# A change to a kernel

A Trainium2 kernel in raw Bass. Each change is traced through the code before it is run; then its result is given, and at the end why.

## The inputs

The reference program's inputs, by name, type and shape:

~~~text
L0_attn_x: float32 [8, 512, 256]
L0_attn_Wq: float32 [256, 256]
L0_attn_Wk: float32 [256, 256]
L0_attn_Wv: float32 [256, 256]
L0_attn_Wb: float32 [256, 4]
L0_attn_conv_q: float32 [256, 1, 4]
L0_attn_conv_k: float32 [256, 1, 4]
L0_attn_conv_v: float32 [256, 1, 4]
L0_attn_g: float32 [64]
L0_attn_Wo: float32 [256, 256]
L0_ffn_centroids: float32 [8, 256]
L0_ffn_ln_g: float32 [8, 256]
L0_ffn_ln_b: float32 [8, 256]
L0_ffn_w1: float32 [8, 256, 1024]
L0_ffn_b1: float32 [8, 1024]
L0_ffn_w2: float32 [8, 1024, 256]
L0_ffn_b2: float32 [8, 256]
~~~

## The kernel

This version passes the check below. Parts that the changes do not touch are left out, as marked.

~~~python
import concourse.bass as bass
from concourse import mybir
from contextlib import ExitStack
P = 128
D = 256
B, L = 8, 512
T = B * L
NT = T // P
TB = L // P
NH, HD = 4, 64
C = 64
NC = L // C
KS = 4
E, F = 8, 1024
FC = F // P
NBLK = NT + E - 1
EPS = 1e-5
LEVELS = [2, 4, 8, 16, 32]
# ... lines 19 to 35 stand in the diff
PRM = {}
_at = 0
for _n, _w in (("taps", 6 * KS), ("ln_g", E * 2), ("ln_b", E * 2), ("b1", E * FC), ("g", 1), ("cw", 2 * (E + NH))):
# ... lines 39 to 41 left out
def block_kernel(nc, x, con, ids, prm, wqkv, wo, w1, w2, b2, out):
# ... lines 43 to 45 left out
    with ctx:
        def sb(name, shape, dt=fp32):
            return ctx.enter_context(nc.sbuf_tensor(name, shape, dt))
        def sem(name):
            return ctx.enter_context(nc.semaphore(name))
        ffn_rows = nc.dram_tensor("ffn_rows", (T, D), fp32, kind="Internal").ap()
        xn_cols = nc.dram_tensor("xn_cols", (2, P, T), fp32, kind="Internal").ap()
# ... lines 53 to 60 left out
        XX = sb("XX", [P, NT, D])
        CO = sb("CO", [P, CON_W])
        PR = sb("PR", [P, PRM_W])
        IDS = sb("IDS", [P, NT + NBLK], i32)
        WQKV = sb("WQKV", [P, 2, 3 * D])
        WOG = sb("WOG", [P, 2, D])
        B2 = sb("B2", [P, E, D])
        def con_(name, lo=0, n=None):
            a, w = CON[name]
            return CO[:, a + lo:a + lo + (w if n is None else n)]
# ... lines 71 to 84 stand in the diff
        BETA = sb("BETA", [P, NT, NH])
        SLOT = sb("SLOT", [P, NT], i32)
        EB = sb("EB", [P, 2, NBLK], i32)
        CUMB = sb("CUMB", [P, E], i32)
        IDX = sb("IDX", [P, NBLK], i32)
        XT = sb("XT", [P, 2, L])
        QKV = sb("QKV", [P, 6, L])
        KK = sb("KK", [P, TB, 3 * D])
        KTT = sb("KTT", [P, 4, L])
        RAW = [sb(f"RAW{i}", [P, KS - 1 + L]) for i in range(2)]
        SQ = sb("SQ", [P, 2, L])
# ... lines 96 to 99 left out
        QC = sb("QC", [P, 2, L])
        XY = sb("XY", [P, 2, L])
# ... lines 102 to 106 left out
        Y2 = sb("Y2", [P, 2, L])
        Q8 = [sb(f"Q8_{i}", [P, 2, NC, CORR]) for i in range(6)]
        A8 = sb("A8", [P, NC, CORR])
        PP = XY[:, :, :].rearrange("p a (c t) -> p a c t", t=P)
        KKf = KK[:, :, :].rearrange("p t c -> p (t c)")
# ... lines 112 to 118 stand in the diff
        HT = sb("HT", [P, FC, P])
        YO = sb("YO", [P, D])
        CUR = [sb(f"CUR{i}", [P, 1], i32) for i in range(2)]
        YT = [H[:, :, :].rearrange("p a b -> p (a b)").rearrange("p (t d) -> p t d", d=D),
              HT[:, :, :].rearrange("p a b -> p (a b)").rearrange("p (t d) -> p t d", d=D)]
        RT = [v[:, a, o:o + 256] for v in (Y2, YS) for a in range(2) for o in (0, 256)]
        RB = SQ[:, :, :].rearrange("p a b -> p (a b)")
# ... lines 126 to 159 stand in the diff
        s_rows_in = sem("rows_in")
# ... lines 161 to 169 stand in the diff
        s_gate_exp = sem("gate_exp")
        s_gates_ready = sem("gates_ready")
        s_counts = sem("counts")
        s_wog_ready = sem("wog_ready")
        s_base_ready = sem("base_ready")
        s_h_ps = sem("h_ps")
        s_xgt_ready = sem("xgt_ready")
# ... lines 177 to 184 stand in the diff
        s_k_rn = sem("k_rn")
        s_coef = sem("coef")
# ... lines 187 to 211 left out
        s_y_fixed = sem("y_fixed")
        s_ysq_ready = sem("ysq_ready")
        s_qsq_ready = sem("qsq_ready")
        s_ys_ready = sem("ys_ready")
# ... lines 216 to 227 stand in the diff
        s_t2_done = sem("t2_done")
        s_t2_read = sem("t2_read")
# ... lines 230 to 235 left out
        rows = "(t p) d -> p t d"
# ... lines 237 to 239 left out
            return v.rearrange("p (n c) -> p n c", c=2 * s)[:, :, half * s:half * s + s]
        def is_block(j):
# ... lines 242 to 298 stand in the diff
                         ).then_inc(s_ld_b2, 16)
            sp.wait_ge(s_slot_scattered, 16 * NT)
            sp.dma_start(IDX[:, :], slot_token.rearrange("(j p) a -> p (j a)", p=P),
                         allow_slow_non_contiguous=True).then_inc(s_idx_loaded, 16)
            for e in range(RING):
                sp.wait_ge(s_ld_w[e], 32)
                sp.sem_inc(s_w_ready, 1)
            sp.wait_ge(s_eblk_ready, 1)
            for e in range(RING, E):
                done = sp.value_load(CUMB[0:1, e - RING:e - RING + 1], min_val=0, max_val=NBLK)
                sp.wait_ge(s_finished, done + 1)
                sp.sem_inc(s_wait_carrier, 1)
                load_w(e)
                sp.wait_ge(s_ld_w[e], 32)
                sp.sem_inc(s_w_ready, 1)
            sp.wait_ge(s_y_out, 16 * NBLK)
            def fetch(g):
                if g >= 2:
                    sp.wait_ge(s_out_stored[g % 2], 16 * (g // 2))
# ... lines 318 to 321 left out
            for g in range(B):
                sp.wait_ge(s_summed, g + 1)
                sp.dma_start(out[g * L:(g + 1) * L, :].rearrange(rows, p=P), YT[g % 2]
                             ).then_inc(s_out_stored[g % 2], 16)
                if g + 2 < B:
                    fetch(g + 2)
            for h in range(2):
# ... lines 329 to 349 stand in the diff
                pool.indirect_dma_start(out=slot_token,
                                        out_offset=bass.IndirectOffsetOnAxis(ap=SLOT[:, t:t + 1], axis=0),
                                        in_=IDS[:, t:t + 1], in_offset=None).then_inc(s_slot_scattered, 16)
            def rows_of(j):
                pool.wait_ge(s_rows_in, 16 * j)
                pool.sem_inc(s_wait_carrier, 1)
                pool.tensor_copy(CUR[0][:, :], IDX[:, bass.ds(j, 1)]).then_inc(s_idx_cur[0], 1)
                pool.wait_ge(s_idx_cur[0], j + 1)
                pool.sem_inc(s_wait_carrier, 1)
                pool.wait_ge(s_xgt_ps, j)
                pool.sem_inc(s_wait_carrier, 1)
# ... lines 361 to 363 left out
            def put(j):
                pool.wait_ge(s_y_out, 16 * j)
                pool.sem_inc(s_wait_carrier, 1)
                pool.tensor_copy(CUR[1][:, :], IDX[:, bass.ds(j, 1)]).then_inc(s_idx_cur[1], 1)
                pool.wait_ge(s_idx_cur[1], j + 1)
                pool.sem_inc(s_wait_carrier, 1)
                pool.wait_ge(s_finished, j + 2)
                pool.sem_inc(s_wait_carrier, 1)
# ... lines 372 to 377 left out
            for h in range(2):
                pool.wait_ge(s_xn2_stored[h], 16 * (B // 2))
# ... lines 380 to 389 left out
            pool.wait_ge(s_y_out, 16 * NBLK)
        @block.vector
        def _(dve):
            n_chain = [0]
            def chain(ins):
# ... lines 395 to 442 stand in the diff
            te = [r.rearrange("p (t e) -> p t e", e=E) for r in RT]
            et = [r.rearrange("p (e t) -> p e t", e=E) for r in RT]
# ... lines 445 to 447 left out
            rank8 = con_("rank8").unsqueeze(1).to_broadcast([P, NT, E])
# ... lines 449 to 459 left out
            chain(dve.tensor_tensor_scan(RT[4], con_("not_first"), RT[3], 0.0, ALU.mult, ALU.add))
# ... lines 461 to 468 left out
            chain(dve.tensor_tensor(et[5], et[5], RSM[:, 2, :].unsqueeze(2).to_broadcast([P, E, NT]), ALU.add))
            chain(dve.tensor_tensor(te[6], PS[6][:, 0:256].rearrange("p (t e) -> p t e", e=E),
                                    RT[5].rearrange("p (e t) -> p t e", e=E), ALU.add))
            chain(dve.tensor_tensor(te[7], te[6], te[2], ALU.mult))
            chain(dve.tensor_reduce(SCR[:, 1, :], te[7], AX, ALU.add))
            dve.tensor_copy(SLOT[:, :], SCR[:, 1, :]).then_inc(s_slots_ready, 1)
            jb = RB[:, 0:NBLK * E].rearrange("p (j e) -> p j e", e=E)
            eb, e3, e6 = (RB[:, 512 + i * 64:512 + i * 64 + NBLK] for i in range(3))
            dve.tensor_copy(CUMB[:, :], RSM[:, 1, :]).then_inc(s_eblk_ready, 1)
            chain(dve.tensor_tensor(jb, con_("block_ids").rearrange("p (j e) -> p j e", e=E),
                                    RSM[:, 1, :].unsqueeze(1).to_broadcast([P, NBLK, E]), ALU.is_ge))
            chain(dve.tensor_reduce(eb, jb, AX, ALU.add))
            chain(dve.tensor_scalar(eb, eb, float(E - 1), None, ALU.min))
# ... lines 482 to 485 left out
            dve.tensor_tensor(EB[:, 1, :], eb, e3, ALU.add).then_inc(s_eblk_ready, 1)
            dve.wait_ge(s_ld_prm, 16)
            dve.wait_ge(s_ld_wo, 16)
            for k in range(2):
                dve.tensor_scalar(WOG[:, k, :], WOG[:, k, :], prm_("g"), None, ALU.mult).then_inc(s_wog_ready, 1)
            dve.sem_inc(s_finished, 1)
# ... lines 492 to 518 left out
            def finish(j):
# ... lines 520 to 522 left out
                dve.tensor_tensor(YO[:, :], PS[7][:, 0:D], B2[:, bass.ds(e, 1), :].rearrange("p a d -> p (a d)"),
                                  ALU.add).then_inc(s_finished, 1)
            def part(todo):
                for j, n in next(todo):
                    if n == 0 and is_block(j + 1):
                        rows_in(j + 1)
                    elif n == 1 and is_block(j - 1):
                        finish(j - 1)
                    elif n == 4 and is_block(j):
# ... lines 532 to 545 stand in the diff
                for h in range(2):
                    q8 = chunks(QKV[:, 4:6, :])[:, h, :, 0:CORR]
                    ins = dve.tensor_tensor(Q8[0][:, h], q8, q8, ALU.mult)
# ... lines 549 to 553 left out
            def back(b, more):
                f = b + 1
                first = isinstance(b, int) and b == 0
# ... lines 557 to 562 left out
                if first:
                    dve.wait_ge(s_xx_ready, B)
                    for h in range(2):
                        dve.wait_ge(s_xn2_stored[h], 16 * (B // 2))
                for p in range(2):
                    for t in (2 * p, 2 * p + 1):
                        dve.wait_ge(s_t1_done, 4 * b + t + 1)
                        ps = PS[(1, 3)[t % 2]]
# ... lines 571 to 626 left out
                dve.scalar_tensor_tensor(WV[:, :].rearrange("p (t c) -> p t c", c=P),
                                         XY[:, 1, :].rearrange("p (t c) -> p t c", c=P), 3.0,
                                         con_("minus_2i").unsqueeze(1).to_broadcast([P, TB, P]),
                                         ALU.mult, ALU.add).then_inc(s_tt_ready, 1)
# ... lines 631 to 634 left out
                for t in range(TB):
                    dve.wait_ge(s_wu_done, 4 * b + t + 1)
                    ps = PS[(3, 1)[t % 2]][:, :]
# ... lines 638 to 649 left out
                    dve.tensor_reduce(KWU[:, :, 2 * t:2 * t + 2], pp.rearrange("p c (n k) -> p c n k", n=2),
                                      AX, ALU.add).then_inc(s_kwu_ready, 1)
# ... lines 652 to 670 left out
                dve.tensor_tensor(Q8[5][:, :, :, :], WU8[:, 0:2], sd8, ALU.mult).then_inc(s_u8_b, 1)
# ... lines 672 to 683 left out
                ins.then_inc(s_y_fixed, 1)
# ... lines 685 to 688 left out
                dve.tensor_tensor(YS[:, :, :], YS[:, :, :], SQ[:, :, :], ALU.add).then_inc(s_ys_ready, 1)
# ... lines 690 to 693 left out
                for h in range(2):
                    dve.wait_ge(s_yn_r, 2 * b + h + 1)
                    dve.tensor_tensor(Y2[:, h, :], Y2[:, h, :], YS[:, h, :], ALU.mult).then_inc(s_o_ready, 1)
# ... lines 697 to 700 left out
                for u in range(2):
                    dve.wait_ge(s_wo_done, 2 * b + u + 1)
# ... lines 703 to 712 stand in the diff
            dve.wait_ge(s_eblk_ready, 3)
            dve.wait_ge(s_ld_b2, 16)
            back(0, True)
            with dve.Fori(1, B - 2) as b:
# ... lines 717 to 720 left out
        @block.scalar
# ... lines 722 to 731 stand in the diff
                n = 6 * f + m
# ... lines 733 to 800 stand in the diff
            act.activation(BETA[:, :, :], AB[:, :, E:E + NH], ACT.Exp, scale=-1.0).then_inc(s_gate_exp, 1)
            def hidden(j, h):
                act.wait_ge(s_h_ps, 2 * j + h + 1)
                if not (isinstance(j, int) and j == 0):
                    act.wait_ge(s_ht_ps, 2 * j + h - 1)
                act.activation(H[:, h, :], PS[4 + h][:, :], ACT.Copy).then_inc(s_h_act, 1)
            def relu(j):
# ... lines 808 to 810 left out
                for c in range(4):
                    ins = act.activation(HT[:, c, :], PS[6][:, c * P:(c + 1) * P], ACT.Relu,
                                         bias=PR[:, bass.ds(e * FC + (PRM["b1"][0] + c), 1)])
                ins.then_inc(s_ht_act, 1)
            def part(todo):
                for j, n in next(todo):
                    if n == 2 and is_block(j):
                        relu(j)
                    elif n == 3 and is_block(j + 1):
# ... lines 820 to 836 stand in the diff
                act.activation(RK[:, :, :], PS[0][:, 0:TB * NH].rearrange("p (t h) -> p t h", t=TB), ACT.Ln
                               ).then_inc(s_k_ln, 1)
                act.wait_ge(s_u8_a, f)
                act.activation(Q8[0][:, :, :, :], PS[0][:, P:2 * P].rearrange("p (h n c) -> p h n c", h=2, n=NC),
                               ACT.Ln).then_inc(s_q8_ln, 1)
                act.wait_ge(s_k_ln, f + 1)
                act.wait_ge(s_t1_read, 4 * f)
                act.activation(CF[:, :, 0, :], RK[:, :, :], ACT.Exp, scale=-0.5).then_inc(s_k_rn, 1)
                act.wait_ge(s_q8_ln, f + 1)
                act.activation(Q8[2][:, :, :, :], Q8[0][:, :, :, :], ACT.Exp, scale=-0.5).then_inc(s_q8_r, 1)
                act.activation(Q8[3][:, :, :, :], Q8[0][:, :, :, :], ACT.Exp, scale=0.5).then_inc(s_q8_n, 1)
                act.wait_ge(s_silu_q, f + 1)
                act.activation(SQ[:, :, :], QKV[:, 4:6, :], ACT.Square, scale=EPS ** 0.5).then_inc(s_qsq_ready, 1)
            def back(b, more):
# ... lines 851 to 867 left out
                act.activation(XY[:, 0, :], PS[3][:, :], ACT.Copy).then_inc(s_xy_ready, 1)
# ... lines 869 to 892 left out
                act.wait_ge(s_y_fixed, b + 1)
                act.wait_ge(s_o_ready, 2 * b)
                act.activation(YS[:, :, :], Y2[:, :, :], ACT.Square, scale=HD ** -0.5).then_inc(s_ysq_ready, 1)
# ... lines 896 to 901 left out
                for h in range(2):
                    act.wait_ge(s_yn_done, 2 * b + h + 1)
                    act.activation(YS[:, h, :], PS[2 + h][:, :], ACT.Ln).then_inc(s_yn_ln, 1)
                    act.wait_ge(s_yn_ln, 2 * b + h + 1)
                    act.activation(YS[:, h, :], YS[:, h, :], ACT.Exp, scale=-0.5).then_inc(s_yn_r, 1)
                if more:
                    head(f)
                    if not (isinstance(b, int) and b == B - 2):
                        load_xt(f + 1)
                part(todo)
                part(todo)
# ... lines 913 to 926 stand in the diff
            with act.Fori(1, B - 2) as b:
                back(b, True)
            back(B - 2, True)
# ... lines 930 to 967 stand in the diff
                    pe.wait_ge(s_ht_dve, j - 1)
                for k in range(2):
                    ins = pe.transpose(PS[6][:, k * P:(k + 1) * P], XG[:, k * P:(k + 1) * P], ident)
# ... lines 971 to 1004 left out
            def part(todo):
                for j, n in next(todo):
# ... lines 1007 to 1011 left out
                    elif n == 1 and is_block(j - 1):
                        down(j - 1, 1)
                    elif n in (2, 4) and is_block(j):
# ... lines 1015 to 1032 stand in the diff
                pe.wait_ge(s_proj_read, 6 * f + 6)
                for t in range(TB):
                    for h in range(2):
                        pe.matmul(PS[0][:, t * NH + 2 * h:t * NH + 2 * h + 2], SQ[:, h, t * P:(t + 1) * P],
# ... lines 1037 to 1039 left out
            def back(b, more):
# ... lines 1041 to 1043 left out
                pe.wait_ge(s_silu_kv, b + 1)
# ... lines 1045 to 1130 left out
                pe.wait_ge(s_ys_ready, b + 1)
# ... lines 1132 to 1140 left out
                for u in range(2):
# ... lines 1142 to 1144 left out
                                            Y2[:, h, t * P:(t + 1) * P], WOG[:, h, :],
                                            start=(h == 0), stop=(h == 1))
# ... lines 1147 to 1163 stand in the diff
            back(0, True)
            with pe.Fori(1, B - 2) as b:
# ... lines 1166 to 1168 left out
def constants():
# ... lines 1170 to 1174 left out
    parts = {
# ... lines 1176 to 1178 left out
        "minus_2i": -2.0 * np.eye(P),
        "tril_rows": np.tile((np.arange(CORR)[None, :] <= np.arange(B)[:, None]).reshape(1, -1), (P, 1)),
        "earlier": (p < q),
        "rank8": np.tile(E - np.arange(E), (P, 1)),
# ... lines 1183 to 1189 stand in the diff
    parts["merge"] = np.concatenate([(p == q) | ((p // (2 * s) == q // (2 * s)) & (p % (2 * s) >= s)
                                                 & (q % (2 * s) < s)) for s in LEVELS], 1)
    out = np.zeros((P, CON_W), np.float32)
    for name, (at, w) in CON.items():
# ... lines 1194 to 1196 left out
def kernel(L0_attn_x, L0_attn_Wq, L0_attn_Wk, L0_attn_Wv, L0_attn_Wb, L0_attn_conv_q, L0_attn_conv_k,
# ... lines 1198 to 1203 left out
    con, ids = constants()
    by_part = lambda v, n: np.asarray(v).reshape(-1, n, P).transpose(2, 0, 1).reshape(P, -1)
    taps = np.concatenate([np.asarray(w).reshape(2, P, KS).transpose(1, 0, 2).reshape(P, 2 * KS)
                           for w in (L0_attn_conv_k, L0_attn_conv_v, L0_attn_conv_q)], 1)
    cw = np.concatenate([np.asarray(L0_ffn_centroids).T, np.asarray(L0_attn_Wb)], 1)
    prm = np.concatenate([taps, by_part(L0_ffn_ln_g, 2), by_part(L0_ffn_ln_b, 2), by_part(L0_ffn_b1, FC),
                          np.tile(np.asarray(L0_attn_g), 2).reshape(P, 1),
# ... lines 1211 to 1223 left out
~~~

## The check

Each version is built for the chip and then run in the instruction-level simulator with its race detector on. The run must end, and the outputs must be finite and agree with the reference within bounds. A version can fail by a data race, a semaphore race, a deadlock, NaN or inf, wrong values, a read of memory that it has not written, or a refusal by the build. The simulator fills memory that was never written with NaN and refuses most reads of bytes that still belong to an earlier tile.

## Change 1, to the kernel above

~~~diff
--- before.py
+++ after.py
@@ -19,17 +19,19 @@
 NL = len(LEVELS)
 CORR = B
 RING = 3
-SETS = 6
 SLOTS = 33
-FIRST_SETS, FIRST_SLOT = 4, 8
-SUM_SLOT = 24
+FIRST_PARTS = (0,) * 8 + (1,) * 20 + (2,) * 5
+LOOP_PARTS = (1,) * 10 + (0,) + (1,) * 10 + (0,) + (1,) * 10 + (0,)
+LAST_PARTS = (2,) * 10 + (1,) * 12 + (0,) * 11
+SUMS = (1,) * 7
+SETS = sum(LOOP_PARTS) // 6
+assert sum(FIRST_PARTS) + (B - 2) * sum(LOOP_PARTS) + sum(LAST_PARTS) == 6 * (NBLK + 1) + 2
 CON = {}
 _at = 0
 for _n, _w in (("ident", P), ("ones", P), ("head_ones", P),
                ("head_cols", 2), ("neg_upper", P), ("first_merge", P),
                ("merge", NL * P), ("minus_2i", P), ("tril_rows", B * CORR), ("earlier", P),
-               ("rank8", E), ("thresholds", E * NT), ("block_ids", NBLK * E), ("not_first", E * NT),
-               ("eps", 1), ("eps_sq", 1)):
+               ("rank8", E), ("thresholds", E * NT), ("block_ids", NBLK * E), ("not_first", E * NT)):
     CON[_n] = (_at, _w)
     _at += _w
 CON_W = _at
@@ -71,14 +73,15 @@
         def prm_(name, lo=0, n=None):
             a, w = PRM[name]
             return PR[:, a + lo:a + lo + (w if n is None else n)]
-        ident, ones, eps = con_("ident"), con_("ones"), con_("eps")
-        eps_sq = con_("eps_sq")
+        ident, ones = con_("ident"), con_("ones")
+        EPSC = sb("EPSC", [P, 2])
+        eps, eps_sq = EPSC[:, 0:1], EPSC[:, 1:2]
         def conv_of(m):
             return QKV[:, m, :] if m < 4 else QC[:, m - 4, :]
         CW = prm_("cw").rearrange("p (k n) -> p k n", k=2)
         ST = [sb(f"ST{h}", [P, TB, 6]) for h in range(2)]
         MV = [sb(f"MV{h}", [P, TB, 2]) for h in range(2)]
-        RS = sb("RS", [P, 4, NT])
+        RS = [sb(f"RS{h}", [P, 4, TB]) for h in range(2)]
         AB = sb("AB", [P, NT, E + NH])
         MX = sb("MX", [P, NT])
         ALPHA = sb("ALPHA", [P, NT])
@@ -112,7 +115,9 @@
         XN = [KKf[:, h * TB * D:(h + 1) * TB * D].rearrange("p (t d) -> p t d", d=D) for h in range(2)]
         XN2 = [KKf[:, 2 * TB * D:3 * TB * D].rearrange("p (t d) -> p t d", d=D),
                KTT[:, 0:2, :].rearrange("p c t -> p (c t)").rearrange("p (t d) -> p t d", d=D)]
-        XTA = [KTT[:, 2:4, :], QC[:, :, :]]
+        XTA = [KTT[:, 2:4, :], XY[:, :, :]]
+        def columns_of(g):
+            return XTA[g % 2] if g else XT[:, :, :]
         XG = sb("XG", [P, D])
         XGT = sb("XGT", [P, 2, P])
         H = sb("H", [P, 2, 512])
@@ -126,34 +131,36 @@
         RSM = sb("RSM", [P, 3, E])
         SCR = sb("SCR", [P, 2, NT])
         PS = [ctx.enter_context(nc.psum_tensor(f"PS{i}", [P, 512], fp32)) for i in range(8)]
-        s_ld_con = sem("ld_con")
+        s_ld_ident = sem("ld_ident")
         s_ld_x = [sem(f"ld_x{i}") for i in range(B)]
         s_ld_prm = sem("ld_prm")
+        s_ld_wqkv = sem("ld_wqkv")
+        s_ld_con = sem("ld_con")
         s_ld_ids = sem("ld_ids")
-        s_x_ready = sem("x_ready")
-        s_slot_filled = sem("slot_filled")
-        s_ld_wqkv = sem("ld_wqkv")
-        s_ld_wo = sem("ld_wo")
         s_xn2_ready = sem("xn2_ready")
-        s_wait_carrier = sem("wait_carrier")
         s_xn2_stored = [sem(f"xn2_stored{i}") for i in range(2)]
         s_xt_ready = sem("xt_ready")
         s_xt_stored = [sem(f"xt_stored{i}") for i in range(2)]
+        s_slot_filled = sem("slot_filled")
+        s_ld_wo = sem("ld_wo")
         s_ld_w = [sem(f"ld_w{i}") for i in range(E)]
-        s_xt_in = sem("xt_in")
         s_ld_b2 = sem("ld_b2")
         s_slot_scattered = sem("slot_scattered")
         s_idx_loaded = sem("idx_loaded")
         s_w_ready = sem("w_ready")
         s_eblk_ready = sem("eblk_ready")
         s_finished = sem("finished")
+        s_wait_carrier = sem("wait_carrier")
         s_y_out = sem("y_out")
         s_out_stored = [sem(f"out_stored{i}") for i in range(2)]
         s_yt_in = [sem(f"yt_in{i}") for i in range(2)]
         s_summed = sem("summed")
+        s_eps_set = sem("eps_set")
         s_pads_zeroed = sem("pads_zeroed")
         s_sd_zero = sem("sd_zero")
         s_xg_zero = sem("xg_zero")
+        s_shift = sem("shift")
+        s_rstd = sem("rstd")
         s_xn_ready = sem("xn_ready")
         s_xx_ready = sem("xx_ready")
         s_slots_ready = sem("slots_ready")
@@ -161,9 +168,9 @@
         s_idx_cur = [sem(f"idx_cur{i}") for i in range(2)]
         s_xgt_ps = sem("xgt_ps")
         s_route_chain = sem("route_chain")
+        s_proj_read = sem("proj_read")
+        s_conv = sem("conv")
         s_stats = sem("stats")
-        s_rstd = sem("rstd")
-        s_shift = sem("shift")
         s_xn_t = sem("xn_t")
         s_ab_ready = sem("ab_ready")
         s_route_a = sem("route_a")
@@ -177,8 +184,6 @@
         s_ht_ps = sem("ht_ps")
         s_y_ps = sem("y_ps")
         s_ht_dve = sem("ht_dve")
-        s_proj_read = sem("proj_read")
-        s_conv = sem("conv")
         s_silu_q = sem("silu_q")
         s_q8_n = sem("q8_n")
         s_q8_sq = sem("q8_sq")
@@ -216,12 +221,13 @@
         s_yn_r = sem("yn_r")
         s_o_ready = sem("o_ready")
         s_proj_done = sem("proj_done")
+        s_xt_in = sem("xt_in")
         s_ksq_ready = sem("ksq_ready")
+        s_silu_kv = sem("silu_kv")
         s_rstd_ln = sem("rstd_ln")
         s_aff_done = sem("aff_done")
         s_h_act = sem("h_act")
         s_ht_act = sem("ht_act")
-        s_silu_kv = sem("silu_kv")
         s_head_ss = sem("head_ss")
         s_k_ln = sem("k_ln")
         s_q8_ln = sem("q8_ln")
@@ -242,57 +248,53 @@
             return not isinstance(j, int) or 0 <= j < NBLK
         def parts_of(b):
             first, last = (isinstance(b, int) and b == n for n in (0, B - 1))
-            js = [SETS * b + (FIRST_SETS - 1 - SETS + r) for r in range(SETS)]
-            if first:
-                js = range(-1, FIRST_SETS - 1)
-            elif last:
-                js = range(FIRST_SETS - 1 + SETS * (B - 2), NBLK + 1)
-            todo = [(j, part) for j in js for part in range(6)]
-            lo, hi = (FIRST_SLOT if first else 0), (SUM_SLOT - 3 if last else SLOTS)
-            places = [[] for _ in range(SLOTS)]
-            for n, p in enumerate(todo):
-                places[lo + n * (hi - lo) // len(todo)].append(p)
-            if last:
-                for g in range(B - 1):
-                    places[SUM_SLOT + g * (SLOTS - SUM_SLOT) // (B - 1)].append((g, 6))
+            counts = FIRST_PARTS if first else LAST_PARTS if last else LOOP_PARTS
+            start = -6 if first else sum(FIRST_PARTS) - 6 + (b - 1) * sum(LOOP_PARTS)
+            places, n = [], 0
+            for at, count in enumerate(counts):
+                here = []
+                for m in range(n, n + count):
+                    if isinstance(b, int):
+                        here.append(((start + m) // 6, m % 6))
+                    else:
+                        here.append((SETS * b + (sum(FIRST_PARTS) // 6 - 1 - SETS + m // 6), m % 6))
+                n += count
+                if last and at >= SLOTS - len(SUMS):
+                    done = sum(SUMS[:at - SLOTS + len(SUMS)])
+                    here += [(done + g, 6) for g in range(SUMS[at - SLOTS + len(SUMS)])]
+                places.append(here)
             return iter(places)
         @block.sync
         def _(sp):
-            sp.dma_start(CO[:, :], con).then_inc(s_ld_con, 16)
+            sp.dma_start(CO[:, 0:P], con[:, 0:P]).then_inc(s_ld_ident, 16)
             for g in range(B):
                 sp.dma_start(XX[:, g * TB:(g + 1) * TB, :],
                              x[g * L:(g + 1) * L, :].rearrange(rows, p=P)).then_inc(s_ld_x[g], 16)
                 if g == 1:
                     sp.dma_start(PR[:, :], prm).then_inc(s_ld_prm, 16)
+                    sp.dma_start(WQKV[:, :, :], wqkv.rearrange("(k p) n -> p k n", p=P)).then_inc(s_ld_wqkv, 16)
+            sp.dma_start(CO[:, P:CON_W], con[:, P:CON_W]).then_inc(s_ld_con, 16)
             sp.dma_start(IDS[:, :], ids).then_inc(s_ld_ids, 16)
             for g in range(B):
-                sp.wait_ge(s_ld_x[g], 16)
-                sp.sem_inc(s_x_ready, 1)
+                h = g % 2
+                sp.wait_ge(s_xn2_ready, g + 1)
+                sp.dma_start(ffn_rows[g * L:(g + 1) * L, :].rearrange(rows, p=P), XN2[h]
+                             ).then_inc(s_xn2_stored[h], 16)
+                if g:
+                    sp.wait_ge(s_xt_ready, g + 1)
+                    for k in range(2):
+                        sp.dma_start(xn_cols[k, :, g * L:(g + 1) * L], XTA[h][:, k, :]
+                                     ).then_inc(s_xt_stored[h], 16)
             sp.wait_ge(s_ld_ids, 16)
             sp.dma_start(slot_token.rearrange("(p j) a -> p (j a)", p=P), IDS[:, NT:NT + NBLK]
                          ).then_inc(s_slot_filled, 16)
-            sp.dma_start(WQKV[:, :, :], wqkv.rearrange("(k p) n -> p k n", p=P)).then_inc(s_ld_wqkv, 16)
             sp.dma_start(WOG[:, :, :], wo.rearrange("(k p) n -> p k n", p=P)).then_inc(s_ld_wo, 16)
-            def store_norms(i, h):
-                sp.wait_ge(s_xn2_ready, 2 * i + h + 1)
-                sp.sem_inc(s_wait_carrier, 1)
-                sp.dma_start(ffn_rows[bass.ds((2 * i + h) * L, L), :].rearrange(rows, p=P),
-                             XN2[h]).then_inc(s_xn2_stored[h], 16)
-                sp.wait_ge(s_xt_ready, 2 * i + h + 1)
-                sp.sem_inc(s_wait_carrier, 1)
-                for k in range(2):
-                    sp.dma_start(xn_cols[k, :, bass.ds((2 * i + h) * L, L)], XTA[h][:, k, :]
-                                 ).then_inc(s_xt_stored[h], 16)
-            with sp.Fori(0, B // 2) as i:
-                for h in range(2):
-                    store_norms(i, h)
             def load_w(e):
                 at = (e % RING) * WE
                 sp.dma_start(W[:, at:at + 2 * F].rearrange("p (k f) -> p k f", k=2),
                              w1[e].rearrange("(k p) f -> p k f", p=P)).then_inc(s_ld_w[e], 16)
                 sp.dma_start(W[:, at + 2 * F:at + WE].rearrange("p (c d) -> p c d", d=D),
                              w2[e].rearrange("(c p) d -> p c d", p=P)).then_inc(s_ld_w[e], 16)
-            sp.wait_ge(s_xt_in, 32)
             for e in range(RING):
                 load_w(e)
             sp.dma_start(B2[:, :, :].rearrange("p e d -> p (e d)"), b2.partition_broadcast(P)
@@ -329,21 +331,27 @@
                 sp.wait_ge(s_out_stored[h], 16 * (B // 2))
         @block.gpsimd
         def _(pool):
+            pool.memset(eps, EPS)
+            pool.memset(eps_sq, EPS * EPS).then_inc(s_eps_set, 1)
             for i in range(2):
                 last = pool.memset(RAW[i][:, 0:KS - 1], 0.0)
             last.then_inc(s_pads_zeroed, 1)
             pool.memset(SD[:, :, 0:1], 0.0).then_inc(s_sd_zero, 1)
             pool.memset(XG[:, :], 0.0).then_inc(s_xg_zero, 1)
-            def residual(i, h):
-                pool.wait_ge(s_xn_ready, 2 * i + h + 1)
-                pool.sem_inc(s_wait_carrier, 1)
-                pool.wait_ge(s_xn2_ready, 2 * i + h + 1)
-                pool.sem_inc(s_wait_carrier, 1)
-                v = XX[:, bass.ds((2 * i + h) * TB, TB), :]
+            for g in range(B):
+                h = g % 2
+                pool.wait_ge(s_shift, g + 1)
+                pool.wait_ge(s_rstd, g + 1)
+                if g >= 2:
+                    pool.wait_ge(s_xn2_stored[h], 16 * (g // 2))
+                for t in range(TB):
+                    ins = pool.tensor_scalar(XN2[h][:, t, :], XX[:, g * TB + t, :], RS[h][:, 1, t:t + 1],
+                                             RS[h][:, 3, t:t + 1], ALU.mult, ALU.add)
+                ins.then_inc(s_xn2_ready, 1)
+                pool.wait_ge(s_xn_ready, g + 1)
+                pool.wait_ge(s_xn2_ready, g + 1)
+                v = XX[:, g * TB:(g + 1) * TB, :]
                 pool.tensor_tensor(v, v, XN[h], ALU.add).then_inc(s_xx_ready, 1)
-            with pool.Fori(0, B // 2) as i:
-                for h in range(2):
-                    residual(i, h)
             pool.wait_ge(s_slots_ready, 1)
             pool.wait_ge(s_slot_filled, 16)
             for t in range(NT):
@@ -395,48 +403,50 @@
                 n_chain[0] += 1
                 ins.then_inc(s_route_chain, 1)
                 dve.wait_ge(s_route_chain, n_chain[0])
-            def tile_of(g, t):
-                return XX[:, bass.ds(g * TB + t, 1), :].rearrange("p a d -> p (a d)")
-            def statistics(g, h):
-                dve.wait_ge(s_x_ready, g + 1)
+            def tap(f, m, j):
+                if j == 0:
+                    dve.wait_ge(s_proj_read, 6 * f + m + 1)
+                else:
+                    dve.wait_ge(s_conv, (6 * f + m) * (KS - 1) + j)
+                v = conv_of(m)
+                dve.scalar_tensor_tensor(v, RAW[m % 2][:, j:j + L], prm_("taps", m * KS + j, 1), v,
+                                         ALU.mult, ALU.add).then_inc(s_conv, 1)
+            def statistics(g):
+                h = g % 2
+                dve.wait_ge(s_ld_x[g], 16)
                 for t in range(TB):
-                    ins = dve.bn_stats(ST[h][:, t, :], tile_of(g, t))
+                    ins = dve.bn_stats(ST[h][:, t, :], XX[:, g * TB + t, :])
                 ins.then_inc(s_stats, 1)
                 dve.wait_ge(s_stats, 2 * g + 1)
-                dve.sem_inc(s_wait_carrier, 1)
                 for t in range(TB):
                     ins = dve.bn_aggr(MV[h][:, t, :], ST[h][:, t, :])
                 ins.then_inc(s_stats, 1)
-            def normalise(i, h):
-                g = 2 * i + h
+            def normalise(g):
+                h = g % 2
                 dve.wait_ge(s_rstd, g + 1)
                 dve.wait_ge(s_stats, 2 * g + 2)
+                if g >= 2:
+                    dve.wait_ge(s_xn2_ready, g - 1)
+                    dve.wait_ge(s_xn_t, g - 1)
+                    dve.wait_ge(s_xx_ready, g - 1)
                 for n in range(2):
-                    ins = dve.scalar_tensor_tensor(RS[:, 2 + n, bass.ds(g * TB, TB)],
-                                                   MV[h][:, :, 0], -1.0,
-                                                   RS[:, n, bass.ds(g * TB, TB)], ALU.mult, ALU.mult)
+                    ins = dve.scalar_tensor_tensor(RS[h][:, 2 + n, :], MV[h][:, :, 0], -1.0, RS[h][:, n, :],
+                                                   ALU.mult, ALU.mult)
                 ins.then_inc(s_shift, 1)
                 dve.wait_ge(s_shift, g + 1)
-                if not (isinstance(i, int) and i == 0):
-                    dve.wait_ge(s_xn_t, g - 1)
-                    dve.wait_ge(s_xx_ready, g - 1)
                 for t in range(TB):
-                    ins = dve.tensor_scalar(XN[h][:, t, :], tile_of(g, t), RS[:, 0, bass.ds(g * TB + t, 1)],
-                                            RS[:, 2, bass.ds(g * TB + t, 1)], ALU.mult, ALU.add)
+                    ins = dve.tensor_scalar(XN[h][:, t, :], XX[:, g * TB + t, :], RS[h][:, 0, t:t + 1],
+                                            RS[h][:, 2, t:t + 1], ALU.mult, ALU.add)
                 ins.then_inc(s_xn_ready, 1)
-            statistics(0, 0)
-            statistics(1, 1)
-            normalise(0, 0)
-            statistics(2, 0)
-            normalise(0, 1)
-            statistics(3, 1)
-            normalise(1, 0)
-            with dve.Fori(2, B // 2) as i:
-                statistics(2 * i, 0)
-                normalise(i - 1, 1)
-                statistics(2 * i + 1, 1)
-                normalise(i, 0)
-            normalise(B // 2 - 1, 1)
+            dve.wait_ge(s_pads_zeroed, 1)
+            statistics(0)
+            for g in range(B):
+                if g + 1 < B:
+                    statistics(g + 1)
+                normalise(g)
+                if g >= 2:
+                    for j in range(KS - 1):
+                        tap(0, g - 2, j)
             dve.wait_ge(s_ab_ready, B)
             dve.wait_ge(s_ld_con, 16)
             aff = AB[:, :, 0:E]
@@ -532,14 +542,6 @@
                         relu(j)
                     elif n == 6:
                         combine(j)
-            def tap(f, m, j):
-                if j == 0:
-                    dve.wait_ge(s_proj_read, 6 * f + m + 1)
-                else:
-                    dve.wait_ge(s_conv, (6 * f + m) * (KS - 1) + j)
-                v = conv_of(m)
-                dve.scalar_tensor_tensor(v, RAW[m % 2][:, j:j + L], prm_("taps", m * KS + j, 1), v,
-                                         ALU.mult, ALU.add).then_inc(s_conv, 1)
             def q8_squares(f):
                 dve.wait_ge(s_silu_q, f + 1)
                 dve.wait_ge(s_q8_n, f)
@@ -703,10 +705,6 @@
                     v = XX[:, bass.ds(b * TB + 2 * u, 2), :]
                     dve.tensor_tensor(v, PS[(1, 3)[u]][:, :].rearrange("p (t d) -> p t d", t=2), v, ALU.add
                                       ).then_inc(s_base_ready, 1)
-            dve.wait_ge(s_pads_zeroed, 1)
-            for m in range(6):
-                for j in range(KS - 1):
-                    tap(0, m, j)
             q8_squares(0)
             dve.wait_ge(s_gates_ready, 2)
             coefficients(0)
@@ -722,10 +720,9 @@
         def _(act):
             log_exp = "natural_log_exp_and_others"
             act.preload_act_table_set(log_exp)
-            act.wait_ge(s_ld_con, 16)
+            act.wait_ge(s_eps_set, 1)
             def load_xt(f):
-                if not (isinstance(f, int) and f == 0):
-                    act.wait_ge(s_proj_done, 6 * f)
+                act.wait_ge(s_proj_done, 6 * f)
                 for k in range(2):
                     act.dma_start(XT[:, k, :], xn_cols[k, :, bass.ds(f * L, L)]).then_inc(s_xt_in, 16)
             def project(f, m):
@@ -733,68 +730,63 @@
                 act.wait_ge(s_proj_done, n + 1)
                 if not (isinstance(f, int) and f == 0 and m < 2):
                     act.wait_ge(s_conv, (KS - 1) * (n - 1))
-                if m == 0:
+                if m == 0 and not (isinstance(f, int) and f == 0):
                     act.wait_ge(s_t1_done, 4 * f)
                     act.wait_ge(s_ksq_ready, f)
-                act.activation(RAW[m % 2][:, KS - 1:KS - 1 + L], PS[0][:, :], ACT.Copy)
-                act.activation(conv_of(m), PS[0][:, :], ACT.Copy, scale=prm_("taps", m * KS + KS - 1, 1)
+                ps = PS[7 if isinstance(f, int) and f == 0 else 0][:, :]
+                act.activation(RAW[m % 2][:, KS - 1:KS - 1 + L], ps, ACT.Copy)
+                act.activation(conv_of(m), ps, ACT.Copy, scale=prm_("taps", m * KS + KS - 1, 1)
                                ).then_inc(s_proj_read, 1)
-            def scales(g, h):
+            def silu_kv(f):
+                act.wait_ge(s_conv, (KS - 1) * (6 * f + 4))
+                act.activation(QKV[:, 0:4, :], QKV[:, 0:4, :], ACT.Silu).then_inc(s_silu_kv, 1)
+            def silu_q(f):
+                act.wait_ge(s_conv, (KS - 1) * (6 * f + 6))
+                act.wait_ge(s_y_fixed, f)
+                act.activation(QKV[:, 4:6, :], QC[:, :, :], ACT.Silu).then_inc(s_silu_q, 1)
+            def squares_k(f):
+                act.wait_ge(s_silu_kv, f + 1)
+                act.wait_ge(s_ys_ready, f)
+                act.activation(SQ[:, :, :], QKV[:, 0:2, :], ACT.Square).then_inc(s_ksq_ready, 1)
+            def scales(g):
+                h = g % 2
                 act.wait_ge(s_stats, 2 * g + 2)
-                act.sem_inc(s_wait_carrier, 1)
-                var = MV[h][:, :, 1]
-                act.activation(RS[:, 0, bass.ds(g * TB, TB)], var, ACT.Ln, bias=eps)
-                act.activation(RS[:, 1, bass.ds(g * TB, TB)], var, ACT.Ln, scale=1.0 + EPS, bias=eps_sq
+                if g >= 2:
+                    act.wait_ge(s_xn_ready, g - 1)
+                    act.wait_ge(s_xn2_ready, g - 1)
+                act.activation(RS[h][:, 0, :], MV[h][:, :, 1], ACT.Ln, bias=eps)
+                act.activation(RS[h][:, 1, :], MV[h][:, :, 1], ACT.Ln, scale=1.0 + EPS, bias=eps_sq
                                ).then_inc(s_rstd_ln, 1)
                 act.wait_ge(s_rstd_ln, g + 1)
-                act.sem_inc(s_wait_carrier, 1)
-                act.activation(RS[:, 0:2, bass.ds(g * TB, TB)], RS[:, 0:2, bass.ds(g * TB, TB)], ACT.Exp,
-                               scale=-0.5).then_inc(s_rstd, 1)
-            def norms(i, h):
-                late = not (isinstance(i, int) and i == 0)
-                g = 2 * i + h
-                act.wait_ge(s_shift, g + 1)
-                if late:
-                    act.wait_ge(s_xn2_stored[h], 16 * i)
-                act.sem_inc(s_wait_carrier, 1)
-                for t in range(TB):
-                    ins = act.activation(XN2[h][:, t, :], XX[:, bass.ds(g * TB + t, 1), :]
-                                         .rearrange("p a d -> p (a d)"), ACT.Identity,
-                                         scale=RS[:, 1, bass.ds(g * TB + t, 1)],
-                                         bias=RS[:, 3, bass.ds(g * TB + t, 1)])
-                ins.then_inc(s_xn2_ready, 1)
+                act.activation(RS[h][:, 0:2, :], RS[h][:, 0:2, :], ACT.Exp, scale=-0.5).then_inc(s_rstd, 1)
+            def affinities(g):
+                act.wait_ge(s_aff_done, g + 1)
+                act.activation(AB[:, g * TB:(g + 1) * TB, :],
+                               PS[4 + g % 2][:, 0:TB * (E + NH)].rearrange("p (t n) -> p t n", t=TB), ACT.Copy
+                               ).then_inc(s_ab_ready, 1)
+            scales(0)
+            for g in range(B):
+                h = g % 2
+                if g + 1 < B:
+                    scales(g + 1)
                 act.wait_ge(s_xn_t, g + 1)
-                if late:
+                if g >= 3:
                     act.wait_ge(s_aff_done, g - 1)
-                    act.wait_ge(s_xt_stored[h], 32 * i)
+                    act.wait_ge(s_xt_stored[h], 32 * ((g - 1) // 2))
                 for k in range(2):
-                    ins = act.activation(XTA[h][:, k, :], PS[2 * h + k][:, :], ACT.Copy)
+                    ins = act.activation(columns_of(g)[:, k, :], PS[2 * h + k][:, :], ACT.Copy)
                 ins.then_inc(s_xt_ready, 1)
-                if late or h:
-                    affinities(g - 1, 1 - h)
-            def affinities(g, h):
-                act.wait_ge(s_aff_done, g + 1)
-                act.activation(AB[:, bass.ds(g * TB, TB), :],
-                               PS[4 + h][:, 0:TB * (E + NH)].rearrange("p (t n) -> p t n", t=TB), ACT.Copy
-                               ).then_inc(s_ab_ready, 1)
-            scales(0, 0)
-            scales(1, 1)
-            norms(0, 0)
-            scales(2, 0)
-            norms(0, 1)
-            with act.Fori(1, B // 2 - 1) as i:
-                scales(2 * i + 1, 1)
-                norms(i, 0)
-                scales(2 * i + 2, 0)
-                norms(i, 1)
-            act.wait_ge(s_xt_stored[0], 32)
-            load_xt(0)
-            scales(B - 1, 1)
-            norms(B // 2 - 1, 0)
-            norms(B // 2 - 1, 1)
-            affinities(B - 1, 1)
-            act.wait_ge(s_ld_prm, 16)
-            project(0, 0)
+                if g:
+                    affinities(g - 1)
+                if g == 1:
+                    act.wait_ge(s_ld_prm, 16)
+                if 1 <= g <= 6:
+                    project(0, g - 1)
+            affinities(B - 1)
+            silu_kv(0)
+            silu_q(0)
+            act.preload_act_table_set(log_exp)
+            squares_k(0)
             act.wait_ge(s_route_a, 1)
             act.wait_ge(s_ab_ready, B)
             act.activation(ALPHA[:, :], MX[:, :], ACT.Exp, scale=-1.0).then_inc(s_gate_exp, 1)
@@ -820,17 +812,6 @@
                         hidden(j + 1, 0)
                     elif n == 5 and is_block(j + 1):
                         hidden(j + 1, 1)
-            def silu_kv(f):
-                act.wait_ge(s_conv, (KS - 1) * (6 * f + 4))
-                act.activation(QKV[:, 0:4, :], QKV[:, 0:4, :], ACT.Silu).then_inc(s_silu_kv, 1)
-            def silu_q(f):
-                act.wait_ge(s_conv, (KS - 1) * (6 * f + 6))
-                act.wait_ge(s_y_fixed, f)
-                act.activation(QKV[:, 4:6, :], QC[:, :, :], ACT.Silu).then_inc(s_silu_q, 1)
-            def squares_k(f):
-                act.wait_ge(s_silu_kv, f + 1)
-                act.wait_ge(s_ys_ready, f)
-                act.activation(SQ[:, :, :], QKV[:, 0:2, :], ACT.Square).then_inc(s_ksq_ready, 1)
             def head(f):
                 act.wait_ge(s_head_ss, f + 1)
                 act.wait_ge(s_k_rn, f)
@@ -913,14 +894,8 @@
                 part(todo)
                 part(todo)
             for h in range(2):
-                act.wait_ge(s_xt_stored[h], 32 * (B // 2))
-            for m in range(1, 6):
-                project(0, m)
+                act.wait_ge(s_xt_stored[h], 32 * (B // 2 - 1 + h))
             load_xt(1)
-            silu_kv(0)
-            silu_q(0)
-            squares_k(0)
-            act.preload_act_table_set(log_exp)
             head(0)
             act.wait_ge(s_eblk_ready, 3)
             back(0, True)
@@ -930,38 +905,51 @@
             back(B - 1, False)
         @block.tensor
         def _(pe):
-            pe.wait_ge(s_ld_con, 16)
-            pe.wait_ge(s_ld_prm, 16)
-            def columns(i, h):
-                g = 2 * i + h
+            pe.wait_ge(s_ld_ident, 16)
+            def project(f, m, k):
+                first = isinstance(f, int) and f == 0
+                if k == 0:
+                    if not (first and m == 0):
+                        pe.wait_ge(s_proj_read, 6 * f + m)
+                    if m == 0 and not first:
+                        pe.wait_ge(s_k_ln, f)
+                        pe.wait_ge(s_q8_ln, f)
+                        pe.wait_ge(s_xt_in, 32 * f)
+                ins = pe.matmul(PS[7 if first else 0][:, :], WQKV[:, k, m * P:(m + 1) * P], XT[:, k, :],
+                                start=(k == 0), stop=(k == 1))
+                if k:
+                    ins.then_inc(s_proj_done, 1)
+            def columns(g):
+                h = g % 2
                 pe.wait_ge(s_xn_ready, g + 1)
-                if not (isinstance(i, int) and i == 0):
+                if g >= 2:
                     pe.wait_ge(s_xt_ready, g - 1)
                 for k in range(2):
                     for t in range(TB):
                         ins = pe.transpose(PS[2 * h + k][:, t * P:(t + 1) * P],
                                            XN[h][:, t, k * P:(k + 1) * P], ident)
                 ins.then_inc(s_xn_t, 1)
-            def affinities(i, h):
-                g = 2 * i + h
+            def affinities(g):
                 n = E + NH
                 pe.wait_ge(s_xt_ready, g + 1)
-                if not (isinstance(i, int) and i == 0):
+                if g >= 2:
                     pe.wait_ge(s_ab_ready, g - 1)
                 for t in range(TB):
                     for k in range(2):
-                        ins = pe.matmul(PS[4 + h][:, t * n:(t + 1) * n], XTA[h][:, k, t * P:(t + 1) * P],
+                        ins = pe.matmul(PS[4 + g % 2][:, t * n:(t + 1) * n], columns_of(g)[:, k, t * P:(t + 1) * P],
                                         CW[:, k, :], start=(k == 0), stop=(k == 1))
                 ins.then_inc(s_aff_done, 1)
-            columns(0, 0)
-            columns(0, 1)
-            affinities(0, 0)
-            with pe.Fori(1, B // 2) as i:
-                columns(i, 0)
-                affinities(i - 1, 1)
-                columns(i, 1)
-                affinities(i, 0)
-            affinities(B // 2 - 1, 1)
+            columns(0)
+            pe.wait_ge(s_ld_prm, 16)
+            for g in range(B):
+                if g + 1 < B:
+                    columns(g + 1)
+                affinities(g)
+                if g == 0:
+                    pe.wait_ge(s_ld_wqkv, 16)
+                if g < 6:
+                    project(0, g, 0)
+                    project(0, g, 1)
             def rows_t(j):
                 pe.wait_ge(s_rows_in, 16 * j + 16)
                 if not (isinstance(j, int) and j == 0):
@@ -1015,18 +1003,6 @@
                         turn(j, (n - 2) // 2)
                     elif n in (3, 5) and is_block(j + 1):
                         up(j + 1, (n - 3) // 2)
-            def project(f, m, k):
-                if k == 0:
-                    pe.wait_ge(s_proj_read, 6 * f + m)
-                    if m == 0 and not (isinstance(f, int) and f == 0):
-                        pe.wait_ge(s_k_ln, f)
-                        pe.wait_ge(s_q8_ln, f)
-                    if m == 0:
-                        pe.wait_ge(s_xt_in, 32 * f + 32)
-                ins = pe.matmul(PS[0][:, :], WQKV[:, k, m * P:(m + 1) * P], XT[:, k, :],
-                                start=(k == 0), stop=(k == 1))
-                if k:
-                    ins.then_inc(s_proj_done, 1)
             def head(f):
                 pe.wait_ge(s_ksq_ready, f + 1)
                 pe.wait_ge(s_q8_sq, f + 1)
@@ -1147,17 +1123,12 @@
                     ins.then_inc(s_wo_done, 1)
                 part(todo)
                 part(todo)
-            pe.wait_ge(s_ld_wqkv, 16)
-            pe.wait_ge(s_xt_ready, B)
-            for k in range(2):
-                project(0, 0, k)
+            pe.wait_ge(s_ld_con, 16)
             pe.wait_ge(s_route_a, 2)
             pe.wait_ge(s_ab_ready, B)
             pe.matmul(PS[6][:, 0:256], con_("earlier"), RT[2], start=True, stop=True)
+            pe.wait_ge(s_proj_read, 6)
             pe.matmul(PS[7][:, 0:256], ones, RT[2], start=True, stop=True).then_inc(s_counts, 1)
-            for m in range(1, 6):
-                for k in range(2):
-                    project(0, m, k)
             pe.wait_ge(s_wog_ready, 2)
             pe.wait_ge(s_eblk_ready, 3)
             head(0)
@@ -1183,7 +1154,6 @@
         "thresholds": np.tile(P * np.arange(NT), (P, E)),
         "block_ids": np.tile(np.repeat(np.arange(NBLK), E), (P, 1)),
         "not_first": np.tile((np.arange(NT) > 0), (P, E)),
-        "eps": np.full((P, 1), EPS), "eps_sq": np.full((P, 1), EPS * EPS),
     }
     x1 = np.eye(P) + ((p == q + 1) & (p % 2 == 1))
     parts["first_merge"] = x1.T
~~~

### Trace

1. The diff, in order.
 - Part counts: `SETS` and the `*_PARTS` tuples replace `FIRST_SETS`, `SUM_SLOT`. `eps`/`eps_sq` move from `CON` to a new SBUF tile `EPSC`.
 - `RS` becomes two tiles by parity. `XTA[1]` moves from `QC` to `XY`, and `columns_of(0)` is `XT`.
 - Semaphores: `s_ld_ident`, `s_eps_set` are new; `s_x_ready` is gone; others are reordered.
 - `parts_of` is rewritten. SP unrolls its stores, splits the `CO` load and loses `wait_ge(s_xt_in, 32)`.
 - Pool writes `XN2` and does the residual.
 - DVE runs the six convolutions of group 0 inside the norm loop, before routing.
 - ACT runs `project(0, ·)`, `silu_kv(0)`, `silu_q(0)`, `squares_k(0)` before the gates.
 - PE projects group 0 into `PS[7]` inside the norm loop.

2. Part counts. FIRST sums to 20+10=30, LOOP to 30, LAST to 20+12=32, and each has 33 entries. 30+6·30+32=242=6·40+2. The first trip gives j=-1..3. Symbolic b=1 gives 5·1-1=4, b=5 gives 24..28; the integer b=6 starts at 174=6·29; the last starts at 204=6·34 and ends at (39,1), which is `finish(38)`. Parts end at slot 21, and the sums g=0..6 fill slots 26..32. The schedule is complete.

3. `EPSC`: Pool memsets both columns and the second increments `s_eps_set`; ACT waits for it before its first use. The value is the same as before. `ident` is in columns 0:P, guarded by `s_ld_ident` on PE. The other constants are behind `s_ld_con` on DVE and PE.

4. `RS`/`MV` reuse by parity. ACT `scales(2)` waits for `s_xn_ready`≥1 and `s_xn2_ready`≥1, so both readers of `RS[0]` are done. DVE `statistics(2)` overwrites `MV[0]` after `normalise(0)` waited for `s_rstd`≥1 and `s_shift`≥1. For g=7 the waits are for 6, naming group 5. Closed.

5. `XN2` on Pool: `tensor_scalar` reads only SBUF, which Pool may do. Group 2 waits for `s_xn2_stored[0]`≥16, group 7 for 48 on parity 1 (groups 1, 3, 5). The residual on `XX` follows waits for both readers, and PE's read of `XN` is protected by `s_xn_t` on DVE. Closed.

6. `XTA`: parity 1 stores groups 1, 3, 5, 7, parity 0 stores 2, 4, 6. ACT at g=3 waits for `s_xt_stored[1]`≥32, at g=4 for `[0]`≥32, at g=7 for 96. The final waits are 96 and 128, which match the totals. `XT` holds group 0, is read by PE until `s_proj_done`=6, and `load_xt(1)` waits for 6. `s_xt_in` is then 32 for f=1, as PE waits. Closed.

7. Does the interleaving deadlock? PE at g=1 waits for `s_proj_read`≥1, given by ACT at g=1, which needs `s_xn_t`≥2 (from PE's g=0 trip) and `s_aff_done`≥1 (from the same trip). ACT's `project(0,5)` at g=6 waits for `s_conv`≥12, which is tap m=3 at DVE's g=5; that needs `s_rstd`≥6, issued by ACT at g=4. `PS[7]` is reused for the counts only after `s_proj_read`≥6. No cycle appears.

8. What else do the early group 0 stages write? `project` writes `RAW`, `QKV` and `QC`; `silu_q` writes `QKV`. `squares_k(0)` writes all of `SQ`: `act.activation(SQ[:, :, :], QKV[:, 0:2, :], ACT.Square)`. Its waits are `s_silu_kv`≥1 and `s_ys_ready`≥0. The other name of that memory is `RB = SQ[:, :, :].rearrange(...)`, unchanged. Routing writes `jb = RB[:, 0:NBLK * E]`, columns 0..311, and `eb, e3, e6` from 512 on, 39 columns each.

9. Was that pair ordered before? Yes: the removed block ran `tap(0, m, j)` on DVE after routing, and `silu_kv(0)` waited for `s_conv`≥12, so the squares came after the last use of `RB`. Now all 18 taps precede `dve.wait_ge(s_ab_ready, B)`, so `s_conv` no longer carries that order.

10. Which write comes last now? ACT runs `squares_k(0)`, then the gate activations with `s_gate_exp`. The Trainium skill states that the ScalarE queue is strict FIFO. The DVE wait on `s_gate_exp` is in omitted lines; the semaphore list has `gate_exp`, `gates_ready`, `counts`, `wog_ready`, suggesting that DVE meets it before the counts, hence before `jb`. In that case the routing write to `RB` is last. If the wait sits later, the two writes are unordered and this is a race.

11. Who reads `SQ`? PE waits for `s_eblk_ready`≥3, after all of routing, then `head(0)` reads `SQ[:, h, t * P:(t + 1) * P]` as squares of k. Nothing rewrites the squares between: `s_ksq_ready` is already 1. Columns 0..311 of half 0 therefore hold 0/1 from `is_ge`, and half 1 begins with block numbers.

12. Is the result finite? Column 8j+e of `jb` is (j ≥ cumulative blocks of expert e). With the first expert non-empty, j=0 gives 0 for all eight columns on every partition. The head sum over partitions for tokens 0..7 is 0. ACT takes `ACT.Ln` of it with no bias, giving -inf, and `ACT.Exp, scale=-0.5` gives +inf in `CF`. Lines 1037 to 1039 are omitted, and no added epsilon is printed. An infinite k scale spreads through the products to NaN in the output.

13. Weighing. Buffer parity, part counts, `XT` and `PS[7]` hold. The fault is `SQ`/`RB`: group 0's squares were moved ahead of a routing phase that still uses the same bytes as scratch. It is met on every schedule, as an overwrite or as an unordered pair. With the gate wait placed as the semaphore order suggests, the accesses are ordered and the zero columns should produce inf through `Ln`. A reported race is the next likeliest form, then finite wrong values.

Verdict before the run: it produces NaN or inf (chance of passing: 4 in 100).

### Result

The version produced NaN or inf.

~~~text
NonfiniteError: dt.float32@PS0_set:[[512, 128], [1, 16]]_acted has 76 nan elements, 3.7109375%
~~~

## Trying a fix

Steps 8, 9 and 11 found the `SQ`/`RB` overwrite. `[512, 128], [1, 16]` is `head(0)` reading 16 columns of `PS[0]`; 76 of 2048 is 3.7109375%. The NaNs are likely `Ln` of negative `e3`/`e6` scratch. `squares_k(0)` must follow `s_eblk_ready` 3 and precede `head(0)`.

~~~diff
--- before.py
+++ after.py
@@ -787,5 +787,4 @@
             silu_q(0)
             act.preload_act_table_set(log_exp)
-            squares_k(0)
             act.wait_ge(s_route_a, 1)
             act.wait_ge(s_ab_ready, B)
@@ -897,4 +896,6 @@
                 act.wait_ge(s_xt_stored[h], 32 * (B // 2 - 1 + h))
             load_xt(1)
+            act.wait_ge(s_eblk_ready, 3)
+            squares_k(0)
             head(0)
             act.wait_ge(s_eblk_ready, 3)
~~~

The third `s_eblk_ready` increment comes from the DVE instruction that reads `eb` and `e3` last, so the squares land after the scratch is dead, and PE still waits for `s_ksq_ready`. What routing needs from ACT, the gate activations among it, stays ahead of the new wait, so no cycle appears. The squares also follow the `s_xt_stored` waits again. The remaining risk is a second fault in left-out lines, such as the new use of `XY`, hidden by the NaN. Chance of passing: 77 in 100.

The patched version passed the check.

The pass confirms that squaring after routing's last scratch reader cures the fault. It does not show what `e3` and `e6` held; the first try guessed that from left-out lines, as the forecast guessed what routing needs from ACT. The patched version was not run on a chip. It gives up squaring group 0 before or alongside routing, while the early projections, taps and SiLU stay. ACT's later wait for `s_eblk_ready` 3 is now redundant.

## Why change 1 failed

The deciding rule is the code's own: one buffer under two names, `SQ` and `RB`, needs an order between the last scratch read and the first write of the values that are to stay. Before the change, the group 0 taps stood after routing on DVE, and `silu_kv(0)` waited for `s_conv`, which carried that order to the squares. A chip would compute on the same overwritten squares, so it is harmed (not run).

The trace in hindsight. The trace's verdict was right. Steps 8, 9 and 11 decided it: they found the alias, the lost order and the reader.
Step 11, "half 1 begins with block numbers": false; `eb` counts experts passed and is capped at `E - 1` = 7, so these are expert numbers.
Step 12, "spreads through the products to NaN in the output": the message places NaN already at the `PS0` logarithm. Its zero sums alone would give -inf there; negative scratch is the likelier source.
Step 10 rested on omitted lines for the `s_gate_exp` wait. The result reports no race, which fits the order guessed, but does not prove it.

To carry over. When a stage is moved ahead of a phase that borrows its output buffer under another name, list every alias of that buffer and find which wait used to put the borrowing first.
